# A change to a kernel

A Trainium2 kernel in raw Bass. Each change is traced through the code before it is run; then its result is given, and at the end why.

## The inputs

From the reference program:

~~~python
kernel_name = 'mk_cond_seq_d4_seqx_r4_331e31'
~~~

The reference program's inputs, by name, type and shape:

~~~text
x: float32 [16, 256, 256]
cond_1024: float32 [16, 256]
mask_BxS_bk0: bool [16, 256]
L0_cond_W_mod: float32 [256, 1536]
L0_cond_b_mod: float32 [1536]
L0_cond_W_qkv: float32 [256, 3072]
L0_cond_W_out: float32 [1024, 256]
L0_cond_b_out: float32 [256]
L0_cond_W1: float32 [256, 1024]
L0_cond_b1: float32 [1024]
L0_cond_W2: float32 [1024, 256]
L0_cond_b2: float32 [256]
L1_cond_norm1_w: float32 [256]
L1_cond_film1_w: float32 [256, 512]
L1_cond_film1_b: float32 [512]
L1_cond_q_w: float32 [256, 256]
L1_cond_q_b: float32 [256]
L1_cond_k_w: float32 [256, 256]
L1_cond_k_b: float32 [256]
L1_cond_v_w: float32 [256, 256]
L1_cond_v_b: float32 [256]
L1_cond_proj_w: float32 [256, 256]
L1_cond_proj_b: float32 [256]
L1_cond_norm2_w: float32 [256]
L1_cond_film2_w: float32 [256, 512]
L1_cond_film2_b: float32 [512]
L1_cond_mlp_w1: float32 [256, 1024]
L1_cond_mlp_b1: float32 [1024]
L1_cond_mlp_w2: float32 [1024, 256]
L1_cond_mlp_b2: float32 [256]
L2_cond_qkv_w: float32 [256, 768]
L2_cond_proj_w: float32 [256, 256]
L2_cond_proj_b: float32 [256]
L2_cond_fc1_w: float32 [256, 1024]
L2_cond_fc1_b: float32 [1024]
L2_cond_fc2_w: float32 [1024, 256]
L2_cond_fc2_b: float32 [256]
L2_cond_ada1_w: float32 [256, 256]
L2_cond_ada1_b: float32 [256]
L2_cond_ada2_w: float32 [256, 1536]
L2_cond_ada2_b: float32 [1536]
L3_cond_W_ada: float32 [256, 256]
L3_cond_b_ada: float32 [256]
L3_cond_ln1_g: float32 [256]
L3_cond_ln1_b: float32 [256]
L3_cond_Wqkv: float32 [3072, 256]
L3_cond_qn_g: float32 [64]
L3_cond_qn_b: float32 [64]
L3_cond_kn_g: float32 [64]
L3_cond_kn_b: float32 [64]
L3_cond_Wout: float32 [256, 1024]
L3_cond_mlp_g: float32 [256]
L3_cond_mlp_b: float32 [256]
L3_cond_Wgate: float32 [8, 256]
L3_cond_fc1s: float32 [8, 1024, 256]
L3_cond_b1s: float32 [8, 1024]
L3_cond_fc2s: float32 [8, 256, 1024]
L3_cond_b2s: float32 [8, 256]
~~~

## The kernel

This version passes the check below. Parts that the changes do not touch are left out, as marked.

~~~python
import math
from contextlib import ExitStack, contextmanager
import numpy as np
import concourse.bass as bass
from concourse import mybir
F32 = mybir.dt.float32
F32R = mybir.dt.float32r
U8 = mybir.dt.uint8
U32 = mybir.dt.uint32
I32 = mybir.dt.int32
ALU = mybir.AluOpType
ACT = mybir.ActivationFunctionType
# ... lines 13 to 45 left out
        def sem(name):
            made.append(ctx.enter_context(nc.semaphore(f"{prefix}_{name}")))
            return made[-1]
# ... lines 49 to 54 left out
def conditioning(nc, t, g):
    with semaphores(nc, "c") as sem, ExitStack() as ctx:
# ... lines 57 to 97 left out
        def _(pe):
            def columns(bank, j, w, col, x):
                for k in range(KD):
                    last = nc.tensor.matmul(bank[:, j * B:(j + 1) * B], w[:, k, col * P:(col + 1) * P],
                                            x[:, k, :], start=(k == 0), stop=(k == KD - 1))
                return last
            def row(bank, w, c0, n, x):
                for k in range(KD):
                    last = nc.tensor.matmul(bank[0:B, 0:n], x[:, k, :], w[:, k, c0:c0 + n],
# ... lines 107 to 127 left out
            for n, bank in enumerate((ps[1], ps[2], ps[3])):
                last = row(bank, ada2, 512 * n, 512, h1)
# ... lines 130 to 193 left out
def split_weights(nc, engines, stage, sems, pieces, centre=None):
# ... lines 195 to 204 left out
    def scalar_share():
        for n, (src, hi, lo, c) in enumerate(pieces):
# ... lines 207 to 210 left out
            nc.scalar.activation(flat(hi), stage[:, n % 2, 0:w], ACT.Copy).then_inc(hi_done, 1)
    def vector_share():
        seen = 0
        for n, (src, hi, lo, c) in enumerate(pieces):
# ... lines 215 to 227 left out
            if lo is None:
                dve.sem_inc(lo_done, 1)
# ... lines 230 to 232 left out
class Attention:
    def __init__(self, name, heads, d, scale, gated, norm, eps):
# ... lines 235 to 240 left out
        self.vw = heads * self.vd
        self.oc = heads * self.vd // P
        self.vpiece = min(512, self.vw)
        self.vpieces = TT * self.vw // self.vpiece
# ... lines 245 to 250 left out
        turns = [("qk", c) for c in range(self.chunks)] + [("v", n) for n in range(self.vpieces)]
# ... lines 252 to 256 left out
                turns.append(("ln", 0))
            if self.qknorm and step + 2 < self.units:
                turns.append(("norm", step + 2))
        if len(turns) % 2:
            turns.append(("spare", 0))
        self.turns = turns
def o_row(a, u, h):
    return 64 * h if a.d == 64 else 64 * (u % 2) + 32 * h
def o_rows(a, u):
    return slice(64 * (u % 2), 64 * (u % 2) + 64) if a.vd == 32 else slice(0, P)
class Residual:
    def __init__(self, nc, dve, nm, n, s, bufs, g, eps):
        self.nc, self.dve, self.nm, self.n, self.s, self.bufs, self.g, self.eps = nc, dve, nm, n, s, bufs, g, eps
    def take(self, i, outs, gate, ready):
        nc, dve, s, (y, y2, stats, mv, ve, rstd, y_bias) = self.nc, self.dve, self.s, self.bufs
        dve.wait_ge(*ready)
        if self.nm[:2] in ("L0", "L2"):
            for t0, k, view in outs:
                if self.nm[:2] == "L2":
                    other = y_bias[:].unsqueeze(1).to_broadcast([P, k, D])
                else:
                    other = gate(t0, k)
                ins = nc.vector.tensor_tensor(y[:, t0:t0 + k, :], view, other, ALU.add if self.nm[:2] == "L2" else ALU.mult)
                ins.then_inc(s["taken"], 1)
            dve.wait_ge(s["taken"], len(outs) * (i + 1))
            return
        dve.wait_ge(s["xh"], i + 1) if self.nm[:2] == "L1" else None
        for t0, k, view in outs:
            tile = self.g["x"][:, bass.ds(i * self.n + t0, k), :]
            nc.vector.tensor_tensor(tile, view, tile, ALU.add).then_inc(s["taken"], 1)
        dve.wait_ge(s["taken"], len(outs) * (i + 1))
    def moments(self, i):
        nc, dve, s, n, (y, y2, stats, mv, ve, rstd, y_bias) = self.nc, self.dve, self.s, self.n, self.bufs
        if self.nm[:2] != "L2":
            return
        for j in range(n):
            nc.vector.bn_stats(stats[:, j, :], y[:, j, :]).then_inc(s["step"], 1)
        dve.wait_ge(s["step"], (2 * n + 2) * i + n)
        dve.sem_inc(s["passed"], 1)
        for j in range(n):
            nc.vector.bn_aggr(mv[:, j, :], stats[:, j, :]).then_inc(s["step"], 1)
        dve.wait_ge(s["step"], (2 * n + 2) * i + 2 * n)
        nc.vector.tensor_scalar(ve[:, 0:n], mv[:, 0:n, 1], self.eps, None, ALU.add).then_inc(s["ve2"], 1)
    def add(self, i, gate):
        nc, dve, s, n, (y, y2, stats, mv, ve, rstd, y_bias) = self.nc, self.dve, self.s, self.n, self.bufs
        if self.nm[:2] in ("L1", "L3"):
            return
        if self.nm[:2] == "L2":
            dve.wait_ge(s["rstd2"], i + 1)
            for j in range(n):
                ins = nc.vector.tensor_scalar(y2[:, j, :], y[:, j, :], mv[:, j, 0:1], rstd[:, j:j + 1],
                                              ALU.subtract, ALU.mult)
            ins.then_inc(s["step"], 1)
            dve.wait_ge(s["step"], (2 * n + 2) * i + 2 * n + 1)
            shaped = lambda v: v.rearrange("p (b t) d -> p b t d", t=TT)
            nc.vector.tensor_tensor(shaped(y[:, 0:n, :]), shaped(y2[:, 0:n, :]), gate, ALU.mult).then_inc(s["step"], 1)
            dve.wait_ge(s["step"], (2 * n + 2) * i + 2 * n + 2)
        dve.wait_ge(s["xh"], i + 1)
        tiles = self.g["x"][:, bass.ds(i * n, n), :]
        nc.vector.tensor_tensor(tiles, y[:, 0:n, :], tiles, ALU.add).then_inc(s["done"], 1)
def attention(nc, t, g, a):
    qknorm, masked = a.qknorm, a.name == "L2a"
    nm, C, U, HN, OC = a.name, a.chunks, a.units, a.hn, a.oc
    NR = len(a.turns)
    AT = {turn: n for n, turn in enumerate(a.turns)}
    bank_of = lambda *turn: ring[AT[turn] % 2]
    NB = 3
    KR = 4 if qknorm else C
    COPY = a.turns[1] if C == 8 else a.turns[0]
    FOLD, HIGH, LOW = a.turns[3:6] if C == 8 else a.turns[1:4]
# ... lines 327 to 332 stand in the diff
        sb = lambda n, s, d=F32: ctx.enter_context(nc.sbuf_tensor(f"{nm}_{n}", s, d))
        pb = lambda n: ctx.enter_context(nc.psum_tensor(f"{nm}_{n}", [P, 512], F32))
        ring = [pb("ring0"), pb("ring1")]
        s_ps = [pb("s0"), pb("s1")]
        st_ps = [pb("st0"), pb("st1")]
        o_ps, sum_ps = pb("o"), pb("sum")
        QW = a.heads * a.d
        wq = [sb(f"wq{j}", [P, KD, QW], F32R) for j in range(2)]
        wk = [sb(f"wk{j}", [P, KD, QW], F32R) for j in range(2)]
        wv = [sb(f"wv{j}", [P, KD, a.vw], F32R) for j in range(2)]
        wo = [sb(f"wo{j}", [P, OC, D], F32R) for j in range(2)]
        means = sb("means", [P, 16])
        xt = [sb(f"xt{j}", [P, KD, N], F32R) for j in range(2)]
        stats = sb("stats", [P, TT, 6])
        mv = sb("mv", [P, TT, 2])
        ve = sb("ve", [P, TT])
        rstd = sb("rstd", [P, TT])
        q32 = None if qknorm else sb("q32", [P, C, N])
        k_hi = sb("k_hi", [P, KR, N], F32R)
        k_lo = sb("k_lo", [P, KR, N], F32R)
        v = sb("v", [P, TT, a.vw])
        q_hi = sb("q_hi", [P, NB, 512], F32R)
        q_lo = sb("q_lo", [P, NB, 512], F32R)
        mx = sb("mx", [P, 4])
        shift = sb("shift", [P, 2, 512], F32R)
        prob = sb("prob", [P, 2, TT, 512])
        stage = prob[:].rearrange("p s t n -> p s (t n)")
        sums = sb("sums", [P, N])
        rsum = sb("rsum", [a.heads, N])
        rsum_hi, rsum_lo = sb("rsum_hi", [P, N], F32R), sb("rsum_lo", [P, N], F32R)
        spread = sb("spread", [P, OC * P], F32R)
        o_raw = sb("o_raw", [P, OC, N])
        o32 = sb("o32", [P, 2, 2 * N])
        y, y2 = (o32[:, j, :].rearrange("p (t d) -> p t d", d=D) for j in range(2))
        xm, xn = o32[:, 0, :].rearrange("p (k n) -> p k n", n=N), y2
        o_hi = sb("o_hi", [P, OC, N], F32R)
        o_lo = sb("o_lo", [P, OC, N], F32R)
        gate = y_bias = None
        if not qknorm:
            gate = sb("gate", [P, 2, D])
        if masked:
            y_bias = sb("y_bias", [P, D])
        if qknorm:
            raw = sb("raw", [P, C, 512])
            sq = sb("sq", [P, 512])
            rq_hi, rq_lo = sb("rq_hi", [P, 512], F32R), sb("rq_lo", [P, 512], F32R)
            qn = sb("qn", [P, 512])
            lnv, rstdq = qn[0:a.heads, :], sq[0:a.heads, :]
            eps_col = sb("eps_col", [P, 1])
        rstd2, ve2 = sb("rstd2", [P, TT]), sb("ve2", [P, TT])
        if masked:
            mask_u8 = sb("mask_u8", [P, TT, B], U8)
            kbias = sb("kbias", [P, TT])
            key_bias = sb("key_bias", [P, TT, B])
            mrow_u8 = sb("mrow_u8", [P, 2, B, N], U8)
            mrow = sb("mrow", [P, 512], F32R)
        landed = [sem("landed0"), sem("landed1")]
        hi_done, lo_done, centred = sem("hi_done"), sem("lo_done"), sem("centred")
        pre, consts = sem("pre"), sem("consts")
        stats_done, aggr_done, ve_done, rstd_done, xn_done = (sem(x) for x in ("stats", "aggr", "ve", "rstd", "xn"))
        xm_done, xhi_done, xlo_done = sem("xm"), sem("xhi"), sem("xlo")
        pe_first = sem("pe_first")
        turn_done, turn_free = sem("turn_done"), sem("turn_free")
        q32_done, khi_done = sem("q32"), sem("khi")
        qhi_done, qlo_done = sem("qhi"), sem("qlo")
        s_done, mx_done, shift_done = sem("s_done"), sem("mx"), sem("shift")
        st_done, p_done, pv_done = sem("st"), sem("p"), sem("pv")
# ... lines 400 to 406 stand in the diff
        rqhi_done, rqlo_done, qn_done, kn_done = (sem(x) for x in ("rqhi", "rqlo", "qn", "kn"))
        ve2_done, rstd2_done, passed_dve = sem("ve2"), sem("rstd2"), sem("passed_dve")
        mask_in, mrow_done, kb_done = sem("mask_in"), sem("mrow"), sem("kb")
        q_of = lambda c: raw[:, c, 0:N] if qknorm else q32[:, c, :]
        pieces = []
        part = lambda w, k, c0, c1: w[k * P:(k + 1) * P, c0:c1]
        for w_dram, dst, width in ((t[nm + "_wq"], wq, QW), (t[nm + "_wk"], wk, QW), (t[nm + "_wv"], wv, a.vw)):
            for k in range(KD):
                centred_piece = qknorm and dst is not wv
                pieces.append((w_dram[k * P:(k + 1) * P, :], dst[0][:, k, :], dst[1][:, k, :], centred_piece))
        for c in range(0, OC, 4):
            n = min(4, OC)
            pieces.append((t[nm + "_wo"][c * P:(c + n) * P, :].rearrange("(c p) n -> p c n", p=P),
                           wo[0][:, c:c + n, :], wo[1][:, c:c + n, :], False))
        pieces.append((t["spread_" + nm], spread[:], None, False))
        NP_ = len(pieces)
        block = ctx.enter_context(nc.Block())
        loader = lambda sp=None, act=None, dve=None: split_weights(
            nc, (sp, act, dve), stage, (landed, hi_done, lo_done), pieces, (means, centred))
        @block.sync
        def _(sp):
            if masked:
                sp.dma_start(mask_u8[:], t["mask_t"].bitcast(U8).rearrange("(k p) b -> p k b", p=P)).then_inc(mask_in, 16)
                for h in range(2):
                    sp.dma_start(mrow_u8[0:1, h, :, :], t["mask"].bitcast(U8).partition_broadcast(1)).then_inc(mask_in, 16)
            loader(sp=sp)[0]()
            if a.gated:
                at = GATE_AT[nm]
                for j in range(2):
                    sp.dma_start(gate[:, j, :], t["gate_rows"][at + j, 0, :].partition_broadcast(P)).then_inc(gate_in, 16)
            elif nm == "L1a":
                sp.dma_start(gate[:, 0, :], t["L1_cond_proj_b"].partition_broadcast(P)).then_inc(gate_in, 16)
            if nm == "L2a":
                sp.dma_start(y_bias[:], t["L2_cond_proj_b"].partition_broadcast(P)).then_inc(gate_in, 16)
            if a.gated:
                extra = 16 if nm == "L2a" else 0
                with sp.Fori(0, B - 1) as i:
                    sp.wait_ge(ep_done, i + 1)
                    for j in range(2):
                        sp.dma_start(gate[:, j, :], t["gate_rows"][at + j, bass.ds(i + 1, 1), :].squeeze(0).partition_broadcast(P)).then_inc(gate_in, 16)
        @block.gpsimd
        def _(pool):
            def gated_wait(s, val):
                pool.wait_ge(s, val)
                pool.sem_inc(passed, 1)
            for rows in [rsum_hi, rsum_lo] + ([rq_hi, rq_lo] if qknorm else []) + ([mrow] if masked else []):
                nc.gpsimd.memset(rows[:].bitcast(F32), 0.0).then_inc(pre, 1)
            def token_rstd(i):
                gated_wait(ve_done, i + 1)
                nc.gpsimd.tensor_tensor(rstd[:], ve[:], g["mhalf"][:, 0:TT], ALU.pow).then_inc(rstd_done, 1)
            if a.norm:
                token_rstd(0)
            def tail(j):
                if a.gated or nm == "L1a":
                    gated_wait(gate_in, (32 * j + 32 + (16 if nm == "L2a" else 0)) if a.gated else 16)
                    gated_wait(xn_done, j + 1)
                    tiles, row = g["x"][:, bass.ds(j * TT, TT), :], gate[:, 1 if a.gated else 0, :]
                    nc.gpsimd.tensor_tensor(tiles, tiles, row.unsqueeze(1).to_broadcast([P, TT, D]), ALU.add).then_inc(xh_done, 1)
                if nm == "L2a":
                    gated_wait(ve2_done, j + 1)
                    nc.gpsimd.tensor_tensor(rstd2[:], ve2[:], g["mhalf"][:, 0:TT], ALU.pow).then_inc(rstd2_done, 1)
            def next_tokens(i):
                if a.norm:
                    token_rstd(i + 1)
            def gains(i):
                col = lambda n: cols[:, COL_AT[n]:COL_AT[n] + 1]
                for c in range(C):
                    gated_wait(qn_done, i * C + c + 1)
                    nc.gpsimd.tensor_scalar(raw[:, c, N:2 * N], qn[:, N:2 * N], col("kn_g2"), col("kn_b2"), ALU.mult, ALU.add)\
                        .then_inc(kn_done, 1)
                    nc.gpsimd.tensor_scalar(q_of(c), qn[:, 0:N], col("qn_g2"), col("qn_b2"), ALU.mult, ALU.add)\
                        .then_inc(q32_done, 1)
                    if c == a.ln_step - 2 and not final_batch(i):
                        next_tokens(i)
            final_batch = lambda i: isinstance(i, int) and i == B - 1
            if qknorm:
                gains(0)
                with pool.Fori(1, B - 1) as i:
                    gains(i)
                gains(B - 1)
            else:
                next_tokens(0)
                with pool.Fori(1, B - 1) as i:
                    if a.one:
                        next_tokens(i)
                    tail(i - 1)
                    if not a.one:
                        next_tokens(i)
                tail(B - 2)
                tail(B - 1)
        @block.scalar
        def _(act):
            def tail_rows(j):
                act.wait_ge(rsum_done, j + 1)
                nc.scalar.activation(rsum_hi[0:a.heads, :], rsum[:], ACT.Copy).then_inc(rsum_hi_done, 1)
            def x_hi(i):
                act.wait_ge(xm_done, i + 1)
                nc.scalar.activation(xt[0][:], xm[:], ACT.Copy).then_inc(xhi_done, 1)
            def over(j, n):
                act.wait_ge(on_done, j * a.pieces + n + 1)
                if a.one:
                    for c in range(2):
                        vb = COL_AT["L1_cond_v_b"] + c
                        ins = nc.scalar.activation(o_hi[:, c, :], o32[:, 0, c * N:(c + 1) * N], ACT.Identity, bias=cols[:, vb:vb + 1])
                else:
                    ins = nc.scalar.activation(o_hi[:, 2 * n:2 * n + 2, :].rearrange("p c n -> p (c n)"), o32[:, n % 2, :], ACT.Copy)
                ins.then_inc(ohi_done, 1)
            def body(i, first, final):
                for kind, c in a.turns:
                    if not first and (kind, c) == HIGH:
                        tail_rows(i - 1)
# ... lines 518 to 523 stand in the diff
                    act.wait_ge(turn_done, i * NR + AT["qk", c] + 1)
                    if qknorm:
                        nc.scalar.activation(raw[:, c, :], bank[:], ACT.Copy).then_inc(raw_done, 1)
                        if c >= 1:
                            act.wait_ge(var_done, i * C + c)
                        nc.scalar.activation(sq[:], bank[:], ACT.Square).then_inc(sq_done, 1)
                    elif nm == "L1a":
                        qb, kb = COL_AT["L1_cond_q_b"] + c, COL_AT["L1_cond_k_b"] + c
                        nc.scalar.activation(q32[:, c, :], bank[:, 0:N], ACT.Identity, bias=cols[:, qb:qb + 1]).then_inc(q32_done, 1)
                        nc.scalar.activation(k_hi[:, c, :], bank[:, N:2 * N], ACT.Identity, bias=cols[:, kb:kb + 1]).then_inc(khi_done, 1)
                    else:
                        nc.scalar.activation(q32[:, c, :], bank[:, 0:N], ACT.Copy).then_inc(q32_done, 1)
                        nc.scalar.activation(k_hi[:, c, :], bank[:, N:2 * N], ACT.Copy).then_inc(khi_done, 1)
                if qknorm:
                    act.wait_ge(var_done, i * C + C)
                    nc.scalar.activation(lnv[:], st_ps[0][0:a.heads, :], ACT.Ln, bias=eps_col[0:a.heads, 0:1], scale=1.0 / a.d).then_inc(ln_done, 1)
                    act.wait_ge(ln_done, i + 1)
                    nc.scalar.activation(rstdq[:], lnv[:], ACT.Exp, scale=-0.5).then_inc(rq_done, 1)
                    act.wait_ge(rq_done, i + 1)
                    nc.scalar.activation(rq_hi[0:a.heads, :], rstdq[:], ACT.Copy).then_inc(rqhi_done, 1)
                def k_high(c):
                    act.wait_ge(kn_done, i * C + c + 1)
                    nc.scalar.activation(k_hi[:, c % KR, :], raw[:, c, N:2 * N], ACT.Copy).then_inc(khi_done, 1)
                def mask_q(u):
                    if a.one:
                        act.wait_ge(q32_done, i * C + C)
                        nc.scalar.activation(q_hi[:, 0, :], q32[:].rearrange("p c n -> p (c n)"), ACT.Copy).then_inc(qhi_done, 1)
                        return
                    c = 2 * u // a.per_chunk
                    act.wait_ge(q32_done, i * C + c + 1)
                    for h in range(2):
                        m = (2 * u + h) % a.per_chunk
                        ins = nc.scalar.activation(q_hi[:, u % NB, h * N:(h + 1) * N], q_of(c), ACT.Copy,
                                                   scale=g["hmask"][:, MASK0 + m:MASK0 + m + 1])
                    ins.then_inc(qhi_done, 1)
                def exp(u):
                    for kt in range(TT):
                        act.wait_ge(st_done, 2 * (i * U + u) + kt + 1)
                        if u >= 2 and kt == 0:
                            act.wait_ge(pv_done, i * U + u - 1)
                        bias = kbias[:, kt:kt + 1] if masked else 0.0
                        nc.scalar.activation(prob[:, u % 2, kt, 0:HN * N], st_ps[kt][:, 0:HN * N], ACT.Exp,
                                             scale=a.scale, bias=bias).then_inc(p_done, 1)
                if not qknorm:
                    mask_q(0)
                for n in LATE:
                    if not first:
                        over(i - 1, n)
                def outputs(u):
                    rows = o_rows(a, u)
                    act.wait_ge(pv_done, i * U + u + 1)
                    if a.one:
                        nc.scalar.activation(o_raw[:].rearrange("p c n -> p (c n)"), o_ps[:], ACT.Copy).then_inc(o_done, 1)
                    else:
                        nc.scalar.activation(o_raw[rows, u // a.upc, :], o_ps[rows, 0:N], ACT.Copy).then_inc(o_done, 1)
                if qknorm:
                    k_high(0)
                    mask_q(0)
                    k_high(1)
                for step in range(U + 3):
                    if step >= 3:
                        outputs(step - 3)
                    if step + 1 < U:
                        mask_q(step + 1)
                    if 1 <= step <= U:
                        exp(step - 1)
                    if qknorm and step + 2 < U:
                        k_high(step + 2)
                    if step == LN_STEP and not final:
                        x_hi(i + 1)
# ... lines 594 to 605 left out
        def _(pe):
# ... lines 607 to 611 left out
            def transposes(bank):
                for k in range(KD):
                    for tt in range(TT):
                        last = nc.tensor.transpose(bank[:, k * N + tt * P:k * N + (tt + 1) * P],
                                                   xn[:, tt, k * P:(k + 1) * P], g["ident"][:])
# ... lines 617 to 621 left out
            def variances(i, c):
                pe.wait_ge(sq_done, i * C + c + 1)
                mm(st_ps[0][0:32, :], g["pair_sel"][:, 30 - 2 * c:62 - 2 * c], sq[:], start=(c == 0), stop=(c == C - 1),
                   skip_group_check=True).then_inc(var_done, 1)
            def take(i, *turn):
                pe.wait_ge(turn_free, i * NR + AT[turn] + 1)
                return bank_of(*turn)
# ... lines 629 to 631 left out
            def over(j, n):
                bank = s_ps[n % 2]
# ... lines 634 to 637 left out
                for h in range(2):
                    c = 2 * n + h
                    mm(bank[:, h * N:(h + 1) * N], spread[:, c * P:(c + 1) * P], rsum_hi[:], start=True, stop=False)
                    last = mm(bank[:, h * N:(h + 1) * N], spread[:, c * P:(c + 1) * P], rsum_lo[:], start=False, stop=True)
                last.then_inc(over_done, 1)
            def project(j, tiles=range(TT)):
                pe.wait_ge(olo_done, (j + 1) * a.pieces)
                for tt in tiles:
                    for c in range(OC):
                        last = three(o_ps[:, tt * D:(tt + 1) * D],
                                     [o[:, c, tt * P:(tt + 1) * P] for o in (o_hi, o_lo)],
                                     [w[:, c, :] for w in wo], c == 0, c == OC - 1)
                    last.then_inc(out_done, 1)
            def body(i, first, final):
                def unused(n):
                    pe.wait_ge(turn_done, i * NR + n)
                    pe.sem_inc(turn_done, 1)
                pe.wait_ge(xlo_done, i + 1)
                for kind, c in a.turns:
                    if (kind, c) == FOLD and not first:
                        fold_sums(i - 1)
                    for n in OVER.get((kind, c), []):
                        if not first:
                            over(i - 1, n)
                    if kind == "qk":
                        bank = take(i, kind, c)
                        for part, w in ((0, wq), (1, wk)):
                            for k in range(KD):
                                last = three(bank[:, part * N:(part + 1) * N],
                                             [w[j][:, k, c * P:(c + 1) * P] for j in range(2)],
                                             [xt[j][:, k, :] for j in range(2)], k == 0, k == KD - 1)
                        last.then_inc(turn_done, 1)
                        if qknorm and c >= 1:
                            variances(i, c - 1)
                    elif kind == "v":
                        if qknorm and c == 0:
                            variances(i, C - 1)
                        tt, c0 = c * a.vpiece // a.vw, c * a.vpiece % a.vw
                        if first and c == 0:
                            pe.wait_ge(lo_done, NP_)
                        bank = take(i, kind, c)
                        for k in range(KD):
                            last = three(bank[:, 0:a.vpiece],
                                         [xt[j][:, k, tt * P:(tt + 1) * P] for j in range(2)],
                                         [wv[j][:, k, c0:c0 + a.vpiece] for j in range(2)], k == 0, k == KD - 1)
                        last.then_inc(turn_done, 1)
# ... lines 684 to 686 left out
                def qk_scale(c):
                    bank = take(i, "norm", c)
                    if c == 0:
                        pe.wait_ge(rqlo_done, i + 1)
                    mm(bank[:], spread[:, c * P:(c + 1) * P], rq_hi[:], start=True, stop=False)
                    mm(bank[:], spread[:, c * P:(c + 1) * P], rq_lo[:], start=False, stop=True).then_inc(turn_done, 1)
                def scores(u):
# ... lines 694 to 700 left out
                    for qt in range(TT):
                        if masked:
                            mm(s_ps[qt][:], g["ones_r"][:], mrow[:], start=True, stop=False, skip_group_check=True)
                        for h in range(HN):
                            if a.one:
                                for c in range(C):
                                    last = mm(s_ps[qt][:, 0:N], q_hi[:, 0, c * N + qt * P:c * N + (qt + 1) * P],
                                              k_hi[:, c, :], start=(c == 0), stop=(c == C - 1))
# ... lines 709 to 714 left out
                def scores_t(u):
                    pe.wait_ge(qlo_done, i * U + u + 1)
                    if qknorm:
                        pe.wait_ge(klo_done, i * C + u + 1)
                    for kt in range(TT):
# ... lines 720 to 723 left out
                        if a.one:
                            for c in range(C):
# ... lines 726 to 734 left out
                def weighted(u):
                    if u or not first:
                        pe.wait_ge(o_done, i * U + u)
                    if u == 0 and not first:
                        pe.wait_ge(rsum_done, i)
                        pe.wait_ge(taken, i)
                    def products(kt, h):
                        hd = HN * u + h
                        ps = prob[:, u % 2, kt, h * N:(h + 1) * N]
                        if a.one:
                            for c in range(C):
# ... lines 746 to 776 left out
                for step in range(U + 2):
# ... lines 778 to 781 left out
                    if step == LN_STEP and final:
                        unused(AT["ln", 0])
                    elif step == LN_STEP:
                        bank = take(i, "ln", 0)
                        pe.wait_ge(xn_done, i + 2)
                        transposes(bank).then_inc(turn_done, 1)
# ... lines 788 to 793 left out
                if ("spare", 0) in AT:
                    unused(NR - 1)
# ... lines 796 to 804 left out
        def _(dve):
# ... lines 806 to 808 left out
            def moments(j):
                if not a.norm:
                    return
                for tt in range(TT):
                    V.bn_stats(stats[:, tt, :], tile(j * TT + tt)).then_inc(stats_done, 1)
                for tt in range(TT):
                    dve.wait_ge(stats_done, TT * j + tt + 1)
                    dve.sem_inc(passed_dve, 1)
                    V.bn_aggr(mv[:, tt, :], stats[:, tt, :]).then_inc(aggr_done, 1)
# ... lines 818 to 825 left out
            def normalise(j):
# ... lines 827 to 830 left out
                for tt in range(TT):
                    if a.norm == "rms":
                        ins = V.tensor_scalar(xn[:, tt, :], tile(j * TT + tt), rstd[:, tt:tt + 1], None, ALU.mult)
                    else:
                        ins = V.tensor_scalar(xn[:, tt, :], tile(j * TT + tt), mv[:, tt, 0:1], rstd[:, tt:tt + 1],
                                              ALU.subtract, ALU.mult)
                ins.then_inc(xn_done, 1)
            def modulate(j, bank):
                for k in range(KD):
                    if nm == "L2a":
                        ins = V.tensor_copy(xm[:, k, :], bank[:, k * N:(k + 1) * N])
                    else:
                        at = MOD_AT[nm]
                        ins = V.tensor_scalar(xm[:, k, :], bank[:, k * N:(k + 1) * N], column(at + k, j),
# ... lines 845 to 849 left out
            dve.sem_inc(turn_free, 2)
# ... lines 851 to 877 left out
                V.tensor_tensor(o32[:, n % 2, :], o_raw[:, 2 * n:2 * n + 2, :].rearrange("p c n -> p (c n)"), s_ps[n % 2][:], ALU.mult)\
                    .then_inc(on_done, 1)
            def o_low(j, n):
                dve.wait_ge(ohi_done, j * a.pieces + n + 1)
                if a.one:
                    for c in range(2):
                        vb = COL_AT["L1_cond_v_b"] + c
                        ins = V.scalar_tensor_tensor(o_lo[:, c, :], o32[:, 0, c * N:(c + 1) * N], cols[:, vb:vb + 1],
                                                     o_hi[:, c, :].bitcast(F32), ALU.add, ALU.subtract)
                else:
                    pair = lambda o: o[:, 2 * n:2 * n + 2, :].rearrange("p c n -> p (c n)")
                    ins = V.tensor_tensor(pair(o_lo), o32[:, n % 2, :], pair(o_hi).bitcast(F32), ALU.subtract)
                ins.then_inc(olo_done, 1)
            res = Residual(nc, dve, nm, TT, {"step": ep_step, "taken": taken, "done": ep_done, "xh": xh_done, "ve2": ve2_done,
                                             "rstd2": rstd2_done, "passed": passed_dve},
                           (y, y2, stats, mv, ve2, rstd2, y_bias), g, a.eps)
            gates_at = lambda j: (gate_in, 32 * j + 32 + (16 if nm == "L2a" else 0))
            the_gate = lambda k: gate[:, 0, :].unsqueeze(1).to_broadcast([P, k, D])
            def take_projection(j):
                dve.wait_ge(out_done, TT * (j + 1))
                dve.wait_ge(olo_done, (j + 1) * a.pieces)
                res.take(j, [(0, TT, o_ps[:].rearrange("p (t d) -> p t d", d=D))], lambda t0, k: the_gate(k),
                         gates_at(j) if a.gated else (out_done, TT * (j + 1)))
            def finish(j):
                res.moments(j)
                res.add(j, the_gate(TT).unsqueeze(1) if a.gated else None)
            def body(i, first, final):
                def unused(n):
                    dve.wait_ge(turn_free, i * NR + n + 2)
                    dve.sem_inc(turn_free, 1)
                if masked and not first:
                    dve.wait_ge(pv_done, i * U)
                if masked:
                    V.tensor_copy(kbias[:], key_bias[:, :, bass.ds(i, 1)].squeeze(2)).then_inc(kb_done, 1)
                    V.tensor_scalar(mrow[0:1, :].rearrange("o (h n) -> o h n", h=2), mrow_u8[0:1, :, bass.ds(i, 1), :].squeeze(2),
                                    1.0, 1.0e30, ALU.subtract, ALU.mult).then_inc(mrow_done, 1)
                owed = []
                def pay(keep=0):
                    while len(owed) > keep and not first:
                        o_low(i - 1, owed.pop(0))
                for n, (kind, c) in enumerate(a.turns):
                    if a.one and not final and n == 0:
                        moments(i + 1)
                    if a.one and not final and (kind, c) == ("v", 0):
                        normalise(i + 1)
                    bank = ring[n % 2]
                    if (kind, c) == COPY and not first:
                        copy_sums(i - 1)
                    if (kind, c) == FOLD and not first:
                        sums_over(i - 1)
                    if (kind, c) == LOW and not first:
                        tail_rows(i - 1)
                    for m in OVER.get((kind, c), []):
                        if not first:
                            pay(1)
                            over(i - 1, m)
                            owed.append(m)
                    if kind == "qk" and qknorm:
                        dve.wait_ge(sq_done, i * C + c + 1)
                        dve.wait_ge(raw_done, i * C + c + 1)
                        dve.sem_inc(turn_free, 1)
                    elif kind == "qk":
                        dve.wait_ge(khi_done, i * C + c + 1)
                        if nm == "L1a":
                            kb = COL_AT["L1_cond_k_b"] + c
                            ins = V.scalar_tensor_tensor(k_lo[:, c, :], bank[:, N:2 * N], cols[:, kb:kb + 1],
                                                         k_hi[:, c, :].bitcast(F32), ALU.add, ALU.subtract)
                        else:
                            ins = V.tensor_tensor(k_lo[:, c, :], bank[:, N:2 * N], k_hi[:, c, :].bitcast(F32),
                                                  ALU.subtract)
# ... lines 948 to 955 stand in the diff
                        over(i - 1, m)
                        owed.append(m)
                pay()
                if qknorm:
                    dve.wait_ge(rqhi_done, i + 1)
                    V.tensor_tensor(rq_lo[0:a.heads, :], rstdq[:], rq_hi[0:a.heads, :].bitcast(F32), ALU.subtract).then_inc(rqlo_done, 1)
                def q_low(u):
                    dve.wait_ge(qhi_done, i * U + u + 1)
                    if a.one:
                        V.tensor_tensor(q_lo[:, 0, :], q32[:].rearrange("p c n -> p (c n)"),
                                        q_hi[:, 0, :].bitcast(F32), ALU.subtract).then_inc(qlo_done, 1)
                        return
                    if u >= NB:
                        dve.wait_ge(st_done, 2 * (i * U + u - NB) + 2)
                    for h in range(2):
                        m = MASK0 + (2 * u + h) % a.per_chunk
                        ins = V.scalar_tensor_tensor(q_lo[:, u % NB, h * N:(h + 1) * N], q_of(2 * u // a.per_chunk),
                                                     g["hmask"][:, m:m + 1],
                                                     q_hi[:, u % NB, h * N:(h + 1) * N].bitcast(F32),
                                                     ALU.mult, ALU.subtract)
                    ins.then_inc(qlo_done, 1)
                def maxes(u):
                    if u or not first:
                        dve.wait_ge(shift_done, i * U + u)
                    for qt in range(TT):
                        dve.wait_ge(s_done, 2 * (i * U + u) + qt + 1)
                        V.tensor_reduce(mx[:, 0:2 * HN].rearrange("p (h q) -> p h q", q=2)[:, :, qt],
                                        s_ps[qt][:, 0:HN * N].rearrange("p (h n) -> p h n", h=HN), AX.X, ALU.max)\
                            .then_inc(mx_done, 1)
                    dve.wait_ge(mx_done, 2 * (i * U + u) + 2)
                    if u >= 2:
                        dve.wait_ge(st_done, 2 * (i * U + u) - 2)
                    n = 2 * HN
                    V.tensor_tensor(shift[:, u % 2, 0:HN * N].rearrange("p (b q) -> p b q", q=P),
                                    g["neg_ident"][:].unsqueeze(1).to_broadcast([P, n, P]),
                                    mx[:, 0:n].unsqueeze(2).to_broadcast([P, n, P]), ALU.mult).then_inc(shift_done, 1)
                def qk_scaled(c):
                    bank = bank_of("norm", c)
                    dve.wait_ge(turn_done, i * NR + AT["norm", c] + 1)
                    if c or not first:
                        dve.wait_ge(q32_done, i * C + c)
                    V.tensor_tensor(qn[:], raw[:, c, :], bank[:], ALU.mult).then_inc(qn_done, 1)
                    dve.wait_ge(qn_done, i * C + c + 1)
                    dve.sem_inc(turn_free, 1)
                def k_low(c):
                    dve.wait_ge(khi_done, i * C + c + 1)
                    V.tensor_tensor(k_lo[:, c % KR, :], raw[:, c, N:2 * N], k_hi[:, c % KR, :].bitcast(F32), ALU.subtract).then_inc(klo_done, 1)
                if qknorm:
                    qk_scaled(0)
                    qk_scaled(1)
                    k_low(0)
                q_low(0)
                for step in range(U + 2):
                    if step < U:
                        maxes(step)
                    if step == LN_STEP and not final:
                        dve.wait_ge(turn_done, i * NR + AT["ln", 0] + 1)
                        modulate(i + 1, bank_of("ln", 0))
                        dve.wait_ge(xm_done, i + 2)
                        dve.sem_inc(turn_free, 1)
                    elif step == LN_STEP:
                        unused(AT["ln", 0])
                    if qknorm and step + 2 < U:
                        qk_scaled(step + 2)
                    if step + 1 < U:
                        q_low(step + 1)
                    if qknorm and step + 1 < U:
                        k_low(step + 1)
                    if step == 0 and not first:
# ... lines 1025 to 1037 left out
                if ("spare", 0) in AT:
                    unused(NR - 1)
# ... lines 1040 to 1054 left out
def mlp(nc, t, g, nm, norm, eps):
    gated = nm != "L1m"
    late = nm == "L2m"
    with semaphores(nc, nm) as sem, ExitStack() as ctx:
# ... lines 1059 to 1080 left out
        passed_dve, taken = sem("passed_dve"), sem("taken")
# ... lines 1082 to 1113 left out
        def _(pool):
            def gated_wait(s, val):
                pool.wait_ge(s, val)
                pool.sem_inc(passed, 1)
# ... lines 1118 to 1146 left out
        def _(act):
            b1 = COL_AT[{"L0m": "L0_cond_b1", "L1m": "L1_cond_mlp_b1", "L2m": "L2_cond_fc1_b"}[nm]]
            def x_hi(j):
                act.wait_ge(xm_done, j + 1)
                nc.scalar.activation(xt[0][:], xm[:], ACT.Copy).then_inc(xhi_done, 1)
            x_hi(0)
            loader(act=act)[1]()
            def body(i, more):
                for m in range(MC):
# ... lines 1156 to 1161 left out
                    nc.scalar.activation(h[0][:, m, :], h32[:, m % 2, :], ACT.Copy).then_inc(hhi_done, 1)
# ... lines 1163 to 1168 left out
        def _(pe):
# ... lines 1170 to 1174 left out
            def transposes(j):
                pe.wait_ge(xn_done, j + 1)
                for k in range(KD):
                    for tt in range(T4):
                        last = nc.tensor.transpose(tp_ps[k][:, tt * P:(tt + 1) * P], xn[:, tt, k * P:(k + 1) * P],
# ... lines 1180 to 1183 left out
            def body(i, more):
# ... lines 1185 to 1194 left out
                for m in range(MC):
                    pe.wait_ge(hlo_done, MC * i + m + 1)
                    for tt in range(T4):
                        last = three(down_ps[tt][:, 0:D], [x[:, m, tt * P:(tt + 1) * P] for x in h],
# ... lines 1199 to 1206 left out
        def _(dve):
            V = nc.vector
            tile = lambda j: g["x"][:, bass.ds(j, 1), :].squeeze(1)
            def normalise(j):
                if not norm:
                    for tt in range(T4):
                        ins = V.tensor_copy(xn[:, tt, :], tile(j * T4 + tt))
                    ins.then_inc(xn_done, 1)
                    return
                for tt in range(T4):
                    V.bn_stats(stats[:, tt, :], tile(j * T4 + tt)).then_inc(stats_done, 1)
                for tt in range(T4):
                    dve.wait_ge(stats_done, T4 * j + tt + 1)
                    dve.sem_inc(passed_dve, 1)
                    V.bn_aggr(mv[:, tt, :], stats[:, tt, :]).then_inc(aggr_done, 1)
# ... lines 1222 to 1230 left out
                for tt in range(T4):
                    if norm == "rms":
                        ins = V.tensor_scalar(xn[:, tt, :], tile(j * T4 + tt), rstd[:, tt:tt + 1], None, ALU.mult)
                    else:
                        ins = V.tensor_scalar(xn[:, tt, :], tile(j * T4 + tt), mv[:, tt, 0:1], rstd[:, tt:tt + 1],
# ... lines 1236 to 1251 left out
            dve.sem_inc(down_free, 1)
            res = Residual(nc, dve, nm, T4, {"step": ep_step, "taken": taken, "done": ep_done, "xh": xh_done, "ve2": ve2_done,
# ... lines 1254 to 1258 left out
            def body(i, first, more):
# ... lines 1260 to 1274 left out
                dve.sem_inc(down_free, 1)
# ... lines 1276 to 1290 left out
def route(nc, t, g, out, moe):
    with semaphores(nc, "r") as sem, ExitStack() as ctx:
# ... lines 1293 to 1347 left out
        def _(act):
            with act.Fori(0, IT // 2) as pair:
                for s in range(2):
                    act.wait_ge(tp_done, 2 * pair + s + 1)
                    nc.scalar.activation(xt[:, s, 1, :], tp_ps[1][:], ACT.Copy).then_inc(xt2_done, 1)
        @block.tensor
        def _(pe):
            mm = nc.tensor.matmul
            pe.wait_ge(const_in, 80)
            def transposes(i, s):
                pe.wait_ge(xs_done, i + 1)
                for k in range(KD):
                    for tt in range(T4):
                        last = nc.tensor.transpose(tp_ps[k][:, tt * P:(tt + 1) * P], xs[:, s, tt, k * P:(k + 1) * P],
                                                   g["ident"][:])
                last.then_inc(tp_done, 1)
            def logits(i, s):
                for tt in range(T4):
                    for k in range(KD):
                        last = mm(lg_ps[s][:, tt * E:(tt + 1) * E], xt[:, s, k, tt * P:(tt + 1) * P], wg[:, k, :],
# ... lines 1368 to 1398 left out
        def _(dve):
# ... lines 1400 to 1443 left out
            def search(n):
# ... lines 1445 to 1453 left out
                dve.sem_inc(passed, 1)
# ... lines 1455 to 1508 left out
def experts(nc, t, g, out, moe):
    nm = "moe"
    with semaphores(nc, nm) as sem, ExitStack() as ctx:
# ... lines 1512 to 1537 left out
        def _(sp):
            sp.dma_start(b2[:], t["L3_cond_b2s"][0, :].partition_broadcast(P)).then_inc(b2_in, 16)
            sp.sem_inc(w1_lo, 1)
            sp.sem_inc(w2_lo, 1)
# ... lines 1542 to 1549 left out
        def _(pool):
            def gated_wait(s, val):
                pool.wait_ge(s, val)
                pool.sem_inc(passed, 1)
# ... lines 1554 to 1562 left out
            def body(e, first, more):
# ... lines 1564 to 1569 left out
                pool.sem_inc(y2_free, 1)
# ... lines 1571 to 1587 left out
        def _(act):
            b1 = COL_AT["L3_cond_b1s"]
            def x_hi(e):
                act.wait_ge(xm_done, e + 1)
                nc.scalar.activation(xt[0][:], xm[:], ACT.Copy).then_inc(xhi_done, 1)
            def body(e, more):
                for m in range(MC):
# ... lines 1595 to 1600 left out
                    nc.scalar.activation(h[0][:, m, :], h32[:, m % 2, :], ACT.Copy).then_inc(hhi_done, 1)
                if more:
                    act.wait_ge(w1_in, 16 * e + 16)
                    nc.scalar.activation(w1[0][:], stage1[:], ACT.Copy).then_inc(w1_hi, 1)
# ... lines 1605 to 1607 left out
                    nc.scalar.activation(w2[0][:], stage2[:], ACT.Copy).then_inc(w2_hi, 1)
            act.sem_inc(w1_hi, 1)
            act.sem_inc(w2_hi, 1)
# ... lines 1611 to 1653 left out
        def _(dve):
            V = nc.vector
            def normalise(e):
# ... lines 1657 to 1660 left out
                for s in range(SC):
                    dve.wait_ge(stats_done, SC * e + s + 1)
                    dve.sem_inc(passed_dve, 1)
# ... lines 1664 to 1710 left out
            dve.sem_inc(down_free, 1)
# ... lines 1712 to 1717 left out
def program(nc, t, out, stop=None):
    with ExitStack() as ctx:
        sb = lambda n, s, d=F32: ctx.enter_context(nc.sbuf_tensor(n, s, d))
        sem = lambda n: ctx.enter_context(nc.semaphore(n))
# ... lines 1722 to 1821 left out
def kernel(**inputs):
# ... lines 1823 to 1826 left out
    t = {n: nc.dram_tensor(f"in_{n}", v.shape, mybir.dt.from_np(v.dtype), kind="ExternalInput").ap()
         for n, v in arrays.items()}
    t["gate_rows"] = nc.dram_tensor("gate_rows", (NGATE, B, D), F32, kind="Internal").ap()
    t["token_rows"] = nc.dram_tensor("token_rows", (B * N, ROW), F32, kind="Internal").ap()
    out = nc.dram_tensor("out_x", (B, N, D), F32, kind="ExternalOutput").ap()
# ... lines 1832 to 1834 left out
~~~

## The check

Each version is built for the chip and then run in the instruction-level simulator with its race detector on. The run must end, and the outputs must be finite and agree with the reference within bounds. A version can fail by a data race, a semaphore race, a deadlock, NaN or inf, wrong values, a read of memory that it has not written, or a refusal by the build. The simulator fills memory that was never written with NaN and refuses most reads of bytes that still belong to an earlier tile.

## Change 1, to the kernel above

~~~diff
--- before.py
+++ after.py
@@ -327,6 +327,7 @@
     OVER = {a.turns[6 + n]: [n] for n in range(a.pieces)} if C == 8 else {}
     LATE = [] if C == 8 else range(a.pieces)
     MASK0 = 0 if a.d == 64 else 2
+    by_scalar = lambda c: C == 8 and c % 2 == 1
     LN_STEP = a.ln_step
     cols = g["cols"]
     with semaphores(nc, nm) as sem, ExitStack() as ctx:
@@ -400,7 +401,7 @@
         rsum_done, rsum_hi_done, rsum_lo_done = sem("rsum"), sem("rsum_hi"), sem("rsum_lo")
         o_done, on_done, ohi_done, olo_done = sem("o_raw"), sem("on"), sem("ohi"), sem("olo")
         klo_done, sums_done, fold_done, over_done = sem("klo"), sem("sums"), sem("fold"), sem("over")
-        out_done, taken = sem("out"), sem("taken")
+        out_done, taken, v_done = sem("out"), sem("taken"), sem("v_done")
         gate_in, ep_done, xh_done, ep_step = sem("gate_in"), sem("ep"), sem("xh"), sem("ep_step")
         passed = sem("passed")
         raw_done, sq_done, var_done, ln_done, rq_done = (sem(x) for x in ("raw", "sq", "var", "lnv", "rq"))
@@ -518,6 +519,10 @@
                     for n in OVER.get((kind, c), []):
                         if not first:
                             over(i - 1, n)
+                    if kind == "v" and by_scalar(c):
+                        tt, c0 = c * a.vpiece // a.vw, c * a.vpiece % a.vw
+                        act.wait_ge(turn_done, i * NR + AT["v", c] + 1)
+                        nc.scalar.activation(v[:, tt, c0:c0 + a.vpiece], bank_of("v", c)[:, 0:a.vpiece], ACT.Copy).then_inc(v_done, 1)
                     if kind != "qk":
                         continue
                     bank = bank_of("qk", c)
@@ -948,8 +953,12 @@
                         ins.then_inc(turn_free, 1)
                     elif kind == "v":
                         tt, c0 = c * a.vpiece // a.vw, c * a.vpiece % a.vw
-                        dve.wait_ge(turn_done, i * NR + n + 1)
-                        V.tensor_copy(v[:, tt, c0:c0 + a.vpiece], bank[:, 0:a.vpiece]).then_inc(turn_free, 1)
+                        if by_scalar(c):
+                            dve.wait_ge(v_done, i * (a.vpieces // 2) + c // 2 + 1)
+                            dve.sem_inc(turn_free, 1)
+                        else:
+                            dve.wait_ge(turn_done, i * NR + n + 1)
+                            V.tensor_copy(v[:, tt, c0:c0 + a.vpiece], bank[:, 0:a.vpiece]).then_inc(turn_free, 1)
                         pay()
                 for m in LATE:
                     if not first:
~~~

### Trace

1. The hunks in order.
 - Hunk 1 adds `by_scalar`, true for odd `c` when `C == 8`.
 - Hunk 2 adds the semaphore `v_done`.
 - Hunk 3, scalar body: for odd v turns, a wait on `turn_done`, then an ACT Copy from the ring bank into `v[:, tt, c0:...]`, incrementing `v_done`.
 - Hunk 4, vector body: for odd v turns, a wait on `v_done` and a `dve.sem_inc(turn_free, 1)` replace the copy; even turns are unchanged.

2. Scope. `C = a.chunks`; the attentions with 8 chunks take the branch, the others have `by_scalar` false and stay as before. `OVER` is nonempty only for `C == 8`. `a.one` reads `q32[:].rearrange("p c n -> p (c n)")` into 512 columns, so with N = 256 (two 128-row token tiles, `TT` of 2) it has C = 2. Thus `a.one` is outside the change. The definition of `chunks` is left out.

3. Number of v turns. `vpiece = min(512, vw)` and `vpieces = TT * vw // vpiece`. With TT = 2, vw of 512 gives 2 pieces, 1024 gives 4, 256 gives 2. In every case the count is even, so `vpieces // 2` equals the number of odd pieces c = 1, 3, ... The vector wait `i * (a.vpieces // 2) + c // 2 + 1`: for vpieces = 4, batch 0: c = 1 gives 1, c = 3 gives 2; batch 1: 3 and 4; last batch B-1: 2(B-1)+2. One scalar increment each, in the same order. The counts match. For the register form of `i`, multiplication by a constant plus a constant has the same form as the existing `i * NR + ...`.

4. Turn indexing. Turns are the C qk chunks, then v pieces, then steps. `AT["v", c]` = 8 + c. Scalar waits `turn_done >= i*NR + 8 + c + 1`; vector formerly waited `i*NR + n + 1` with n = 8 + c. These are equal. `bank_of("v", c)` is `ring[(8 + c) % 2]`, that is `ring[1]` for odd c; the vector's `bank = ring[n % 2]` agrees. Shapes: bank is [P, 512], v slice [P, vpiece]; F32 to F32. ScalarE may read PSUM and write SBUF.

5. Who increments `turn_done`? The tensor engine, on the last matmul of a turn, plus `unused`'s `pe.sem_inc` at the ln/spare turns, which is gated by `pe.wait_ge(turn_done, i * NR + n)`. So value i*NR + 8 + c + 1 is met only by that turn's matmul. The scalar wait is a threshold: can PE be ahead with another increment? PE takes turn n with `turn_free >= i*NR + n + 1`, initial 2, so it may be one turn ahead; matmuls complete in order. This closes.

6. `turn_free` ordering: who increments it and is the new `dve.sem_inc` ordered with the previous increment? The previous turn's increment is on the VectorE copy's completion (v, c-1): `V.tensor_copy(...).then_inc(turn_free, 1)`. The new `dve.sem_inc` is a sequencer instruction; it can execute while the preceding copy is still in flight. The PE wait for turn n+1 is `turn_free >= i*NR + n + 2`, so which increments can meet it? Let T = i*NR. At start `turn_free` = 2. After freeing turns 0..k the value is T+k+3. Turn n requires T+n+1, meaning turns 0..n-2 freed. Take c = 0 (n = 8) by copy, c = 1 (n = 9) by `sem_inc`. PE at turn 10 waits 11, meaning turns 0..8 freed: 2+9 = 11. If the sem_inc for turn 9 fires before the copy of turn 8 has completed, the value is 2+8 (turns 0..7) + 1 = 11, and PE would overwrite `ring[0]` while the copy still reads it. Can it fire so early? The sem_inc is gated by `v_done >= 1`, which follows the scalar copy of turn 9, which follows `turn_done` of turn 9. PE's turn 9 needs turn 7's free only, so nothing in that chain waits for the turn 8 copy's completion.

7. Question: is there a wait on the vector queue between the copy of turn 8 and the sem_inc that covers the copy? After the copy comes `pay()`, which may run `o_low(i-1, ...)`: it waits `ohi_done` and issues a vector instruction, but only when `owed` is nonempty and `not first`. On the first batch, nothing: `while len(owed) > keep and not first`. `OVER` turns: `over` also sits under `not first`. `COPY`, `FOLD`, `LOW` are turns 1, 3 and 5 for C = 8, under `not first` too. So in the first batch the vector stream is: wait `turn_done` 9; copy with inc; wait `v_done` 1; sem_inc. The wait on `v_done` orders the sem_inc after the scalar copy of turn 9, not after the vector copy of turn 8.

8. How the kernel guards elsewhere. `unused(n)` on the vector side does `dve.wait_ge(turn_free, i * NR + n + 2)` before its `sem_inc`, exactly the full count of all earlier frees. `qk_scaled` does `dve.wait_ge(qn_done, i * C + c + 1)` before `dve.sem_inc(turn_free, 1)`, and `modulate` is followed by `dve.wait_ge(xm_done, i + 2)`. The qk branch with qknorm uses `sem_inc` after waits on `sq_done` and `raw_done`, but its predecessors are also sem_incs, gated in order. The new branch lacks the `turn_free` wait. The Trainium skill's PSUM page warns that the sequencer only waits for earlier instructions to be dispatched, not complete, so an increment there is no completion signal.

9. Does timing excuse it? The copy of turn 8 starts when `turn_done` reaches 9; turn 9's matmuls (three per k, KD of them) may already run, and the scalar copy then follows. In practice the vector copy likely finishes first, but the ordering is not enforced, and a race detector reads ordering by semaphores. The PE wait for 11 can be met by either the copy's increment or the sem_inc: two differently ordered increments from one engine, one at datapath completion and one at the sequencer. That is the semaphore race form; the data consequence is the PE's write into `ring[0]` against the vector read.

10. Would the wait at turn 10 be seen as one that different increments can meet? Turn 8's increment and turn 9's increment are unordered, and the wait value 11 needs only one of them. The earlier code had consecutive copies on the vector datapath, in strict FIFO, whose completion increments were ordered. If vpieces is 2, turn 10 is a norm or ln turn, with `take` waiting 11 the same way; the finding stands.

11. Remaining places: readers of `v`. The `weighted` products read `v` after the turns. Odd pieces are now written by ACT; the tensor side waits in `weighted` begin with `o_done`, and the products' `p_done` waits are left out. `exp` on the scalar engine comes after the v copies in the same FIFO, so a `p_done` wait would cover scalar writes. The even pieces are covered by a later increment of VectorE compute that PE waits for before it reads `v`, such as `qlo_done` in `scores_t`.

12. Overwriting `v` next batch: the scalar's write of batch i+1 follows the previous batch's `weighted` matmuls; scalar `outputs(U-1)` waits `pv_done >= i*U + U` before that on the same engine. PE itself issues the next turns after them as well. This closes.

13. Deadlock: scalar reaches the v turns after its qk turns and, for `HIGH` and `OVER` turns, waits `rsum_done` and `on_done`. If an OVER turn is a v turn, scalar `over` waits `on_done`, which vector issues in its own `over` at that same turn, before its `v_done` wait. Vector `pay(1)` before it waits only for earlier `ohi_done`. With m = 0, 1, 2 and 3 at turns 6, 7, 8 and 9, no cycle appears. The scalar v copy waits `turn_done`, for which PE needs only frees two turns earlier. No cycle.

14. Forecast: counts, banks, shapes and reuse of `v` close. The unguarded `dve.sem_inc(turn_free, 1)` directly after an in-flight copy with `.then_inc(turn_free, 1)` does not. It is present on the first batch with no intervening wait, so a semaphore race on `turn_free` should be reported first, ahead of the resulting PSUM data race.

Verdict before the run: it fails with a semaphore race (chance of passing: 8 in 100).

### Result

The version failed with a semaphore race.

~~~text
SemaphoreRace: DVE (I-2402) increments semaphore 128:L0a_turn_free from 11 to 12 and is not ordered after PE (I-1011)'s wait for it >= 11, which can be met by DVE (I-2400) (incremented it to 11) and also by this update: on hardware the wait may pass after either.
~~~

## Trying a fix

Step 6, with step 8 for the missing guard, found it: PE (I-1011)'s wait for 11 at turn 10 of L0a_turn_free can be met by the copy DVE (I-2400) or by the `sem_inc` DVE (I-2402). The `sem_inc` must first wait for every earlier free, as `unused` does.

~~~diff
--- before.py
+++ after.py
@@ -956,4 +956,5 @@
                         if by_scalar(c):
                             dve.wait_ge(v_done, i * (a.vpieces // 2) + c // 2 + 1)
+                            dve.wait_ge(turn_free, i * NR + n + 2)
                             dve.sem_inc(turn_free, 1)
                         else:
~~~

Before turn n is freed, the count is 2 + i * NR + n, so the added wait asks for exactly the earlier frees: 11 at turn 9. The `sem_inc` to 12 then follows the copy's increment. The wait cannot deadlock, because all those increments are already issued on the vector queue. The remaining risk is a hidden race on `v`, whose tensor-side waits are partly left out, though later vector and scalar semaphores likely cover both writers. Chance of passing: 90 in 100.

The patched version passed the check.

The run confirms that the added wait clears the reported race and that no second fault shows in the simulator; the patched version was not run on a chip. The patch cures the fault and keeps the change: ScalarE still copies the odd pieces. The vector queue now waits for the preceding copy to complete before it frees the odd turn. The forecast's word on who covers `v` rested partly on left-out lines.

## Why change 1 failed

The rule that decides the case is in the Trainium skill's PSUM page: a sequencer increment waits for earlier instructions to be dispatched, not to complete. Before the change, two copies in VectorE's FIFO each incremented `turn_free` on their own completion, so the order held without a wait. After the change, the `sem_inc` to 12 was ordered neither after PE's wait for 11 nor after the copy's increment that this wait counted; either order would have made it safe. A chip can be harmed, by an overwrite or a bank collision, though neither version was run on one.

The trace in hindsight. Step 6 decided it, with the wait value of turn 10 and the two increments that can meet it. Step 7 found no covering wait in the first batch, and step 8 named the `unused` guard that the repair uses. These three hold.

Step 9's count "three per k" rests on the left-out `three`. Step 11's `p_done` waits and step 13's `OVER` pieces rest on left-out lines. Step 13 is also wrong that PE needs only frees two turns earlier: at v turn 0 it also waits for `lo_done` in the first batch, and with `qknorm` for `sq_done` in `variances`. Step 14's "no intervening wait" is loose: the `v_done` wait stands between the copy and the `sem_inc`, but does not cover the copy. The pass of the patched version bears out, for the checker, what steps 11, 12 and 13 conclude about `v`, its reuse and deadlock. The PSUM overwrite that step 9 named as the consequence is removed with the same wait.

To carry over. When a completion increment on an engine's copy is replaced by a sequencer `sem_inc` on the same counting semaphore, check that a wait or an explicit drain proves the preceding instruction's increment has landed, or that the `sem_inc` is ordered after every wait that it could otherwise help to meet too early. A wait on another engine's copy proves neither unless that copy is itself ordered after the increment or the wait in question.
